# A change to a kernel

A Trainium2 kernel in raw Bass. Each change is traced through the code before it is run; then its result is given, and at the end why.

## The inputs

The reference program's inputs, by name, type and shape:

~~~text
x: float32 [4, 1024, 512]
cond_512: float32 [4, 256]
itok_BxS_0_999: int32 [4, 1024]
itok_BxS_0_4: int32 [4, 1024]
cond_64: float32 [4, 64]
fside_Bx32_0: float32 [4, 32]
mask_BxS_ik0: int32 [4, 1024]
L0_cond_k_aff_w: float32 [512, 256]
L0_cond_k_aff_b: float32 [512]
L0_cond_k_w: float32 [512, 512]
L0_cond_k_b: float32 [512]
L0_cond_o_aff_w: float32 [512, 256]
L0_cond_o_aff_b: float32 [512]
L0_cond_o_w: float32 [512, 512]
L0_cond_o_b: float32 [512]
L1_cond_pw_g: float32 [500, 512]
L1_cond_pw_b: float32 [500, 512]
L1_cond_cp_g: float32 [5, 512]
L1_cond_cp_b: float32 [5, 512]
L1_cond_tm_g: float32 [5, 512]
L1_cond_tm_b: float32 [5, 512]
L1_cond_ms_g: float32 [3, 512]
L1_cond_ms_b: float32 [3, 512]
L1_cond_mem_W1: float32 [256, 512]
L1_cond_mem_b1: float32 [512]
L1_cond_mem_W2: float32 [512, 512]
L1_cond_mem_b2: float32 [512]
L1_cond_mem_g: float32 [512]
L1_cond_mem_be: float32 [512]
L1_cond_noi_W1: float32 [64, 512]
L1_cond_noi_b1: float32 [512]
L1_cond_noi_W2: float32 [512, 512]
L1_cond_noi_b2: float32 [512]
L1_cond_noi_g: float32 [512]
L1_cond_noi_be: float32 [512]
L1_cond_res_W1: float32 [32, 512]
L1_cond_res_b1: float32 [512]
L1_cond_res_W2: float32 [512, 512]
L1_cond_res_b2: float32 [512]
L1_cond_res_g: float32 [512]
L1_cond_res_be: float32 [512]
L1_cond_int_W1: float32 [3072, 512]
L1_cond_int_b1: float32 [512]
L1_cond_int_W2: float32 [512, 512]
L1_cond_int_b2: float32 [512]
L1_cond_int_g: float32 [512]
L1_cond_int_be: float32 [512]
L1_cond_aw: float32 [6]
~~~

## The kernel

This version passes the check below. Parts that the changes do not touch are left out, as marked.

~~~python
import numpy as np
import concourse.bass as bass
from concourse import mybir
from contextlib import ExitStack
F32 = mybir.dt.float32
F32R = mybir.dt.float32r
BF16 = mybir.dt.bfloat16
F16 = mybir.dt.float16
I32 = mybir.dt.int32
U32 = mybir.dt.uint32
ALU = mybir.AluOpType
ACT = mybir.ActivationFunctionType
AX = mybir.AxisListType
NG = 32
NT = 16
# ... lines 16 to 26 left out
    def put(self, eng, fn, key=None, needs=(), dma=False):
        waits = []
        for n in needs:
            if n is not None and n[1] >= 0:
                waits.append(self.value[n])
        inc = None
        if key is not None:
            step = 16 if dma else 1
            name = "pro_" + eng if key[0] in PROLOGUE else key[0]
            assert self.owner.setdefault(name, eng) == eng, key
            self.count[name] = self.count.get(name, 0) + step
            self.value[key] = (name, self.count[name])
            inc = (name, step)
        self.items[eng].append((waits, fn, inc))
# ... lines 41 to 52 left out
def build(nc, A, out):
    Q = Queues()
    put = Q.put
    ctx = ExitStack()
    with ctx:
# ... lines 58 to 65 left out
        beint = sb("beint", [128, 512])
        biasT = sb("biasT", [128, 512], BF16)
        GT = {n: sb("G" + n, [128, 512], BF16) for n in "ths"}
        PT = sb("PT", [128, 512], BF16)
        w6 = sb("w6", [128, 6])
# ... lines 71 to 73 left out
        W1 = {(n, p): sb(f"W1{n}{p}", [128, 4, 512], F32R) for n in "xtsh" for p in "hl"}
        WL = {(n, p): sb(f"W{n}{p}", [128, 4, 512], F32R) for n in ("k", "o", "2") for p in "hl"}
# ... lines 76 to 80 left out
        mh = cst[:, 4:5]
# ... lines 82 to 103 left out
        with pro:
            psb = lambda n, s, d=F32: sb(n, s, d, pro)
            P = dict(
                h=psb("p_h", [128, 512]), hT=psb("p_hT", [128, 4, 128]),
                L0=psb("p_L0", [128, 4, 96]), L1=psb("p_L1", [128, 4, 96]), L2=psb("p_L2", [128, 4, 96]),
                t0=psb("p_t0", [128, 512]), t1=psb("p_t1", [128, 512]), t2=psb("p_t2", [128, 512]),
# ... lines 110 to 120 left out
        pgb = sb("pgb", [128, 1024])
# ... lines 122 to 126 left out
        def tok_bank():
            s = tok_n[0] % 2
            tok_n[0] += 1
            free, tok_free[s] = tok_free[s], None
            return s, ps[f"tok{s}"], free
        def xp_bank():
            s = xp_n[0] % 2
            xp_n[0] += 1
            free, xp_free[s] = xp_free[s], None
            return s, ps[f"xp{s}"], free
        y_n = [0]
        y_free = [(), ()]
        def y_buf():
            s = y_n[0] % 2
            y_n[0] += 1
            free, y_free[s] = y_free[s], None
            return s, ytmp[s], free
        slots = [(f"ring{i}", t) for i, t in enumerate(ring)]
        r_n = [0]
        r_free = {}
        r_use = {}
        def load_chunk(src, slot=None):
            if slot is None:
                slot = slots[r_n[0] % len(slots)]
                r_n[0] += 1
            name, t = slot
            n = r_use[name] = r_use.get(name, -1) + 1
            free, r_free[name] = r_free.get(name, ()), None
            put("sp", lambda e: e.dma_start(t, src), (name, n), free, dma=True)
            return name, t, (name, n)
# ... lines 157 to 162 left out
        def consts():
            put("sp", lambda e: e.dma_start(P["condT"][:, :, :], A["condT"]), ("c_cond", 0), dma=True)
            put("act", lambda e: e.dma_start(P["abc"][:, :, :], A["affb"]), ("c_abc", 0), dma=True)
            put("act", lambda e: e.dma_start(cst[:, :], A["cst"]), ("c_cst", 0), dma=True)
            put("act", lambda e: e.dma_start(ident[:, :], A["ident"]), ("c_id", 0), dma=True)
            put("act", lambda e: e.dma_start(P["t0"][:, :], A["rows_b"]), ("c_rb", 0), dma=True)
            put("act", lambda e: e.dma_start(selT[:, :, :], A["selT"]), ("c_sel", 0), dma=True)
            put("dve", lambda e: e.memset(eps5, 1e-5), ("c_eps", 0))
            put("dve", lambda e: e.memset(P["L2"][:, :, :], 0.0), ("c_z", 0))
            put("pool", lambda e: e.memset(BD12[:, :, :, :, :].bitcast(U32), 0), ("c_bd12", 0))
            put("pool", lambda e: e.memset(BD3[:, :, :, :].bitcast(U32), 0), ("c_bd3", 0))
            put("pool", lambda e: e.memset(ids[:, :], 0), ("c_ids", 0))
        def consts2():
            put("act", lambda e: e.dma_start(maskL[:, :], A["maskL"]), ("c_mL", 0), dma=True)
            put("act", lambda e: e.dma_start(maskR[:, :], A["maskR"]), ("c_mR", 0), dma=True)
            put("act", lambda e: e.dma_start(P["aw"][:, :], A["aw"].partition_broadcast(128)), ("c_aw", 0), dma=True)
            put("act", lambda e: e.dma_start(pidx[:, :], A["pidx"]), ("c_pidx", 0), dma=True)
            put("act", lambda e: e.dma_start(P["tabT"][:, :, :], A["tabT"]), ("c_tabT", 0), dma=True)
        def consts3():
            put("sp", lambda e: e.dma_start(gint[:, :], A["int_g"].partition_broadcast(128)), ("c_gi", 0), r_free["cgi"], dma=True)
            put("sp", lambda e: e.dma_start(beint[:, :], A["int_be"].partition_broadcast(128)), ("c_be", 0), r_free["cbe"], dma=True)
        def split3(src, dst, tag, needs):
# ... lines 185 to 205 stand in the diff
            put("dve", lambda e: e.tensor_reduce(small[:, 1:2], aw[:, :], axis=AX.X, op=ALU.max), ("wm", 0), [("c_aw", 0)])
            put("dve", lambda e: e.tensor_scalar(aw[:, :], aw[:, :], small[:, 1:2], None, ALU.subtract), ("ws", 0), [("wm", 0)])
            put("act", lambda e: e.activation(aw[:, :], aw[:, :], ACT.Exp), ("we", 0), [("ws", 0)])
            put("dve", lambda e: e.tensor_reduce(small[:, 2:3], aw[:, :], axis=AX.X, op=ALU.add), ("wd", 0), [("we", 0)])
            put("dve", lambda e: e.reciprocal(small[:, 3:4], small[:, 2:3]), ("wr", 0), [("wd", 0)])
            put("dve", lambda e: e.tensor_scalar(w6[:, :], aw[:, :], small[:, 3:4], None, ALU.mult), ("w6", 0), [("wr", 0)])
# ... lines 212 to 218 stand in the diff
            cs = [load_chunk(A[nm + "_affT"][st], aff_slots[L][st]) for st in range(2)]
            for kt in range(4):
                for st in range(2):
                    put("pe", lambda e, kt=kt, st=st: mm(
                        e, bank[:, kt * 4:kt * 4 + 4], cs[st][1][:, kt * 128:kt * 128 + 128], P["condT"][:, st, :], start=(kt == 0 and st == 0)),
                        ("sty", L) if (kt == 3 and st == 1) else None, [cs[st][2], ("c_cond", 0), *free])
            for c in cs:
                r_free[c[0]] = (("sty", L),)
            put("dve", lambda e: e.tensor_tensor(
                styl[:, L, :, :], bank[:, 0:16].rearrange("p (k b) -> p k b", b=4),
                P["abc"][:, L, :].unsqueeze(2).to_broadcast([128, 4, 4]), ALU.add), ("styl", L), [("sty", L), ("c_abc", 0)])
            xp_free[s] = (("styl", L),)
            put("dve", lambda e: e.tensor_tensor(P["st2"][:, L, :, :], styl[:, L, :, :], styl[:, L, :, :], ALU.mult), ("stsq", L), [("styl", L)])
        def demodulation(L):
            nm = "ko"[L]
            cs = kept[L] = [load_chunk(A[nm + "_wT"][kt], w_slots[L][kt]) for kt in range(4)]
            s, bank, free = xp_bank()
            for kt in range(4):
# ... lines 237 to 239 left out
                for ob in range(4):
                    put("pe", lambda e, y=y, kt=kt, ob=ob: mm(e, bank[:, ob * 4:ob * 4 + 4], y[:, ob * 128:ob * 128 + 128], P["st2"][:, L, kt, :], start=(kt == 0 and ob == 0)),
                        ("dmm", L * 4 + kt) if ob == 3 else None, [("wsq", L * 4 + kt), ("stsq", L), *free])
                y_free[ys] = (("dmm", L * 4 + kt),)
            v = P["v"][:, L, :]
            put("dve", lambda e: e.tensor_scalar(v, bank[:, 0:16], 1e-8, None, ALU.add), ("dme", L), [("dmm", L * 4 + 3)])
            xp_free[s] = (("dme", L),)
            put("pool", lambda e: e.tensor_tensor(dmT[:, L, :], v, mh.to_broadcast([128, 16]), ALU.pow), ("dmp", L), [("dme", L), ("c_cst", 0)])
        kept = {}
        def mod_rows(b, L):
            n = b * 2 + L
            s, bank, free = xp_bank()
            for ob in range(4):
                put("pe", lambda e, ob=ob: mm(e, bank[:, ob * 128:ob * 128 + 128], dmT[:, L, ob * 4 + b:ob * 4 + b + 1].to_broadcast([128, 128]), ident[:, :], start=(ob == 0)),
                    ("dbc", n) if ob == 3 else None, [("dmp", L), ("c_id", 0), *free])
            put("act", lambda e: e.copy(dmb[:, :], bank[:, :]), ("dmb", n), [("dbc", n), ("stt", 4 * n - 1)])
            xp_free[s] = (("dmb", n),)
        def mod_load(b, L, kts):
            for kt in kts:
                mod_chunk[b, L, kt] = kept[L][kt] if b == 0 else load_chunk(A["ko"[L] + "_wT"][kt])
        mod_chunk = {}
        def mod_weights(b, L, kts):
            nm = "ko"[L]
            n = b * 2 + L
            last_use = ("A", 8 * b - 1) if L == 0 else ("O", 8 * b - 1)
            ys_ = {}
            for kt in [*kts, None]:
                if kt is not None:
                    c = mod_chunk[b, L, kt]
                    ys, y, yf = y_buf()
                    ys_[kt] = ys, y
                    put("dve", lambda e, c=c, y=y, kt=kt: e.scalar_tensor_tensor(
                        out=y[:, :], in0=c[1], scalar=styl[:, L, kt, b:b + 1], in1=dmb[:, :], op0=ALU.mult, op1=ALU.mult),
                        ("stt", 4 * n + kt), [c[2], ("dmb", n), ("styl", L), *yf])
                    r_free[c[0]] = (("stt", 4 * n + kt),)
                    put("act", lambda e, y=y, kt=kt: e.copy(WL[nm, "h"][:, kt, :], y[:, :]), ("mwh", 4 * n + kt), [("stt", 4 * n + kt), last_use])
                kp = kts[-1] if kt is None else kt - 1
                if kp >= kts[0]:
                    ys, y = ys_[kp]
                    put("dve", lambda e, y=y, kt=kp: e.tensor_tensor(WL[nm, "l"][:, kt, :], y[:, :], WL[nm, "h"][:, kt, :].bitcast(F32), ALU.subtract),
                        ("mwl", 4 * n + kp), [("mwh", 4 * n + kp), last_use])
                    y_free[ys] = (("mwl", 4 * n + kp),)
            mw_done[b, L] = [("mwh", 4 * n + 3), ("mwl", 4 * n + 3)]
        mw_done = {}
        nw = [0]
        def split_weight(y, ykeys, H, Lo, kt, eng):
            i = nw[0]
            nw[0] += 1
            put("act", lambda e: e.copy(H[:, kt, :], y), ("wh", i), ykeys)
            put(eng, lambda e: e.tensor_tensor(Lo[:, kt, :], y, H[:, kt, :].bitcast(F32), ALU.subtract), ("wl", i), [("wh", i)])
            return (("wh", i), ("wl", i))
# ... lines 291 to 297 stand in the diff
        w2_done = [()]
        nets = [("mem", 0, (0, 1)), ("noi", 32, (2,)), ("res", 64, (3,))]
        def zeros(bank, i, needs):
            z0 = P["L2"][:, :, :].rearrange("p a b -> p (a b)")
            put("pe", lambda e: mm(e, bank[:, 0:384], z0[:, 0:128], z0, start=True), None, needs)
            put("pe", lambda e: mm(e, bank[:, 384:512], z0[:, 0:128], z0[:, 0:128]), ("mz", i))
        def mlp1():
            h, hT = P["h"], P["hT"]
            bank = ps["acc1"]
            zeros(bank, 0, [("c_z", 0)])
            for i, (n, r, cs_) in enumerate(nets):
                for j, ci in enumerate(cs_):
                    sl, c, key = load_chunk(A[n + "_w1"][j])
                    put("pe", lambda e, r=r, ci=ci, c=c: mm(e, bank[r:r + 4, :], P["condT"][:, ci, :], c), ("m1", i * 2 + j), [key])
# ... lines 312 to 318 stand in the diff
            s, bank2, free = xp_bank()
            for kt in range(4):
                put("pe", lambda e, kt=kt: e.transpose(bank2[:, kt * 128:kt * 128 + 128], h[:, kt * 128:kt * 128 + 128], ident[:, :]),
                    ("mt", kt), [("mh2", 0), ("c_id", 0), *free])
            put("act", lambda e: e.copy(hT[:, :, :].rearrange("p a b -> p (a b)"), bank2[:, :]), ("mhT", 0), [("mt", 3)])
            xp_free[s] = (("mhT", 0),)
            yield
        def mlp2():
            h, hT = P["h"], P["hT"]
            bank = ps["acc1"]
            zeros(bank, 1, [("mh", 0)])
            for i, (n, r, _) in enumerate(nets):
                for kt in range(4):
                    sl, c, key = load_chunk(A[n + "_w2"][kt])
                    put("pe", lambda e, r=r, kt=kt, c=c: mm(e, bank[r:r + 4, :], hT[:, kt, r:r + 4], c),
                        ("m2", i * 4 + kt), [key, ("mhT", 0)])
                    r_free[sl] = (("m2", i * 4 + kt),)
                    yield
            cv = [load_chunk(A["rows_v"][j]) for j in (1, 2, 3)]
            put("dve", lambda e: e.tensor_tensor(h[:, :], bank[:, :], cv[0][1], ALU.add), ("mv0", 0), [("m2", 11), cv[0][2], ("mt", 3)])
            r_free[cv[0][0]] = (("mv0", 0),)
            bs = small[:, 8:14]
            mv = small[:, 14:16]
            put("dve", lambda e: e.bn_stats(bs, h[:, :]), ("mv1", 0), [("mv0", 0)])
            put("dve", lambda e: e.bn_aggr(mv, bs), ("mv2", 0), [("mv1", 0)])
            put("pool", lambda e: e.tensor_tensor(small[:, 16:17], mv[:, 1:2], eps5, ALU.add), ("mv3", 0), [("mv2", 0), ("c_eps", 0)])
            put("pool", lambda e: e.tensor_tensor(small[:, 17:18], small[:, 16:17], mh, ALU.pow), ("mv4", 0), [("mv3", 0), ("c_cst", 0)])
            put("dve", lambda e: e.tensor_scalar(h[:, :], h[:, :], mv[:, 0:1], small[:, 17:18], ALU.subtract, ALU.mult), ("mv5", 0), [("mv4", 0)])
            put("dve", lambda e: e.tensor_tensor(h[:, :], h[:, :], cv[1][1], ALU.mult), ("mv6", 0), [("mv5", 0), cv[1][2]])
            r_free[cv[1][0]] = (("mv6", 0),)
            put("dve", lambda e: e.tensor_tensor(h[:, :], h[:, :], cv[2][1], ALU.add), ("mv7", 0), [("mv6", 0), cv[2][2]])
            r_free[cv[2][0]] = (("mv7", 0),)
            yield
            s, bank2, free = xp_bank()
            for kt in range(4):
                put("pe", lambda e, kt=kt: e.transpose(bank2[:, kt * 128:kt * 128 + 128], h[:, kt * 128:kt * 128 + 128], ident[:, :]),
                    ("mu", kt), [("mv7", 0), *free])
            put("act", lambda e: e.copy(hT[:, :, :].rearrange("p a b -> p (a b)"), bank2[:, :]), ("vT", 0), [("mu", 3), ("m2", 11)])
            xp_free[s] = (("vT", 0),)
            yield
        spec = [("m", 2, "hT", 0, 4, 64), ("n", 3, "hT", 32, 4, 64), ("r", 4, "hT", 64, 4, 64),
                ("t", 1, "tabT", 32, 5, 0), ("s", 5, "tabT", 64, 3, 32), ("h", 0, "tabT", 0, 5, 0)]
        block_of = {"h": 0, "t": 1, "m": 2, "n": 3, "r": 4, "s": 5}
        Pp = ps["acc0"]
# ... lines 363 to 369 stand in the diff
            return t
        def w1_ths(j, free, start=False):
            name = spec[j][0]
            t = table_rows(j, j - 3, free)
# ... lines 374 to 380 stand in the diff
        def w1_x():
            Ls = [table_rows(j, j, [("Pm", 4 * j + 3)]) for j in range(3)]
            for kt in range(4):
                xacc = (P["h"], P["t1"])[kt % 2]
                for j in range(3):
                    name, w = spec[j][:2]
                    sl, c, key = load_chunk(A["int_w1"][block_of[name] * 4 + kt])
                    i = 12 + kt * 3 + j
                    put("pe", lambda e, j=j, kt=kt, c=c: mm(e, Pp[0:96, :], Ls[j][:, kt, :], c), ("Pm", i), [key, ("lb", 3 * j + 2)])
                    if j == 0:
                        put("dve", lambda e, c=c, w=w, xacc=xacc: e.tensor_scalar(xacc[:, :], c, w6[:, w:w + 1], None, ALU.mult), ("xa", 3 * kt), [key, ("mu", 3), ("s3_6", 3), *xfree[kt % 2]])
                    else:
                        put("dve", lambda e, c=c, w=w, xacc=xacc: e.scalar_tensor_tensor(out=xacc[:, :], in0=c, scalar=w6[:, w:w + 1], in1=xacc[:, :], op0=ALU.mult, op1=ALU.add),
                            ("xa", 3 * kt + j), [key, ("xa", 3 * kt + j - 1)])
                    r_free[sl] = (("Pm", i), ("xa", 3 * kt + j))
                    yield
                xfree[kt % 2] = split_weight(xacc[:, :], [("xa", 3 * kt + 2)], W1["x", "h"], W1["x", "l"], kt, "pool")
# ... lines 398 to 404 stand in the diff
            yield
        xfree = [(), ()]
        w1_done = {}
        def load_x(g):
            put("sp", lambda e: e.dma_start(xraw[:, :, :], A["xT"][g]), ("ldx", g), [("xlo", g - 1), ("xhi", g - 1)], dma=True)
        def load_tok(g):
            s = g % 4
            put("sp", lambda e: e.dma_start(xb[s][:, :], A["x"][g * 128:g * 128 + 128, :]), (f"ldt{s}", g), [(f"out{s}", g - 4), *(r_free[f"cxb{s}"] if g in (2, 3) else [])], dma=True)
        def split_x(g):
            put("act", lambda e: e.copy(xhi[:, :, :], xraw[:, :, :]), ("xhi", g), [("ldx", g), ("A", g - 1)])
            put("pool", lambda e: e.tensor_tensor(xlo[:, :, :], xraw[:, :, :], xhi[:, :, :].bitcast(F32), ALU.subtract), ("xlo", g), [("xhi", g), ("ldx", g), ("A", g - 1)])
        qslot = {}
        def stage_A(g):
            s, bank, free = tok_bank()
            b = g // 8
            for kt in range(4):
                put("pe", lambda e, kt=kt: three(e, bank[:, :], xhi[:, kt, :], xlo[:, kt, :], WL["k", "h"][:, kt, :], WL["k", "l"][:, kt, :], kt == 0),
                    None, [("xhi", g), ("xlo", g), *mw_done[b, 0], *free])
            put("pe", lambda e: mm(e, bank[:, :], selT[:, 0, :], biasT[:, :]), ("A", g), [("c_sel", 0), ("s3_6", 0)])
            put("dve", lambda e: e.transpose(q[:, :].rearrange("p (t h) -> p h t", h=16), bank[:, :].rearrange("p (h t) -> p h t", h=16)),
                ("qT", g), [("A", g), ("q3", g - 1), ("q2", g - 1)])
            tok_free[s] = (("qT", g),)
        def stage_A1(g):
            put("act", lambda e: e.copy(q12[:, :, 0], q[:, :]), ("q1", g), [("qT", g), *q12_used(g)])
            put("pool", lambda e: e.tensor_tensor(q[:, :], q[:, :], q12[:, :, 0], ALU.subtract), ("qr", g), [("q1", g), ("qT", g)])
        def q12_used(g):
            return [("S", g - 1), ("VT", g - 1), ("bdq", g - 1)]
        def stage_A2(g):
            put("act", lambda e: e.copy(q12[:, :, 1], q[:, :]), ("q2", g), [("qr", g), *q12_used(g)])
            put("pool", lambda e: e.tensor_tensor(q3[:, :], q[:, :], q12[:, :, 1], ALU.subtract), ("q3", g), [("q2", g), ("S", g - 1), ("VT3", g - 1), ("bdq3", g - 1)])
        def stage_bdq(g):
            for i in range(4):
                r = slice(32 * i, 32 * i + 32)
                put("dve", lambda e, i=i, r=r: e.tensor_copy(BD12[r, :, i, :, :].rearrange("p g m t -> p g (m t)"), q12[r, :, :].rearrange("p (g m) t -> p g (m t)", g=16)),
                    ("bdq", g) if i == 3 else None, [("q1", g), ("q2", g), ("AV", g - 1), ("c_bd12", 0)])
            for i in range(4):
                r = slice(32 * i, 32 * i + 32)
                put("act", lambda e, i=i, r=r: e.copy(BD3[r, :, i, :], q3[r, :].rearrange("p (g m) -> p g m", g=16)),
                    ("bdq3", g) if i == 3 else None, [("q3", g), ("S", g - 1), ("c_bd3", 0)])
# ... lines 444 to 466 left out
        def stage_S1(g):
# ... lines 468 to 470 left out
            put("dve", lambda e: e.tensor_tensor(v(SE), v(att), mx.unsqueeze(2).to_broadcast([128, 16, 32]), ALU.subtract),
                ("sub", g), [("mx", g), ("aTr", g - 1), ("sty", 1)])
            put("act", lambda e: e.activation(SE[:, :], SE[:, :], ACT.Exp, scale=SCALE), ("exp", g), [("sub", g)])
        def stage_E(g):
            v = by_head
            put("dve", lambda e: e.transpose(ET[:, :], SE[:, :]), ("ET", g), [("exp", g), ("nT2", g - 1), ("sty", 1)])
            put("act", lambda e: e.copy(e12[:, :, 0], ET[:, :]), ("e1", g), [("ET", g), ("bde", g - 1)])
            put("dve", lambda e: e.tensor_reduce(den, v(SE), axis=AX.X, op=ALU.add), ("den", g), [("exp", g)])
            put("dve", lambda e: e.tensor_tensor(e12[:, :, 1], ET[:, :], e12[:, :, 0], ALU.subtract), ("e2", g), [("e1", g), ("ET", g), ("bde", g - 1)])
# ... lines 480 to 484 left out
        def stage_AV(g):
            att = ps["att1"]
            def run(e, j):
                c = slice(j * 32, j * 32 + 32)
                o = att[:, c]
                w1 = BD12[:, j, :, :, 0].rearrange("p a b -> p (a b)").bitcast(F16)
                w2 = BD12[:, j, :, :, 1].rearrange("p a b -> p (a b)").bitcast(F16)
                mm(e, o, w1, v12[:, c, 0], start=(j == 0))
                mm(e, o, w1, v12[:, c, 1])
                mm(e, o, w1, v3[:, c])
                mm(e, o, w2, v12[:, c, 0])
                return mm(e, o, w2, v12[:, c, 1])
            for j in range(16):
                put("pe", lambda e, j=j: run(e, j), ("AV", g) if j == 15 else None, [("bde", g), ("VT", g), ("VT3", g), ("norm", g - 1)])
            v = by_head
            put("dve", lambda e: e.tensor_tensor(v(SE), v(att), rden.unsqueeze(2).to_broadcast([128, 16, 32]), ALU.mult), ("norm", g), [("AV", g), ("rden", g), ("den", g), ("ET", g)])
            put("dve", lambda e: e.transpose(ET[:, :].rearrange("p (h g t) -> p g t h", h=16, t=2), SE[:, :]), ("nT", g), [("norm", g), ("e1", g), ("e2", g)])
            put("dve", lambda e: e.transpose(SE[:, :], ET[:, :]), ("nT2", g), [("nT", g)])
        def stage_aTr(g):
            s, bank, free = xp_bank()
            for c in range(4):
                put("pe", lambda e, c=c: e.transpose(bank[:, c * 128:c * 128 + 128], SE[:, c * 128:c * 128 + 128], ident[:, :]),
                    ("aTr", g) if c == 3 else None, [("nT2", g), ("c_id", 0), *free])
            v = bank[:, :].rearrange("p (c t) -> p c t", c=4)
            put("act", lambda e: e.copy(ahi[:, :, :], v), ("ahi", g), [("aTr", g), ("O", g - 1)])
            av_bank[g] = s, v
        av_bank = {}
        def stage_alo(g):
            s, v = av_bank[g]
            put("dve", lambda e: e.tensor_tensor(alo[:, :, :], v, ahi[:, :, :].bitcast(F32), ALU.subtract), ("alo", g), [("ahi", g), ("O", g - 1)])
            xp_free[s] = (("alo", g),)
# ... lines 516 to 518 left out
        def stage_O(g):
            s, bank, free = tok_bank()
# ... lines 521 to 535 left out
        def stage_v(g):
            pg, pb = pgb[:, 0:512], pgb[:, 512:1024]
# ... lines 538 to 551 left out
        def xpose(g, src, needs, key):
            s, bank, free = xp_bank()
# ... lines 554 to 566 left out
        def stage_x1T2(g):
            s, v, h = xt[g]
            k = g // 2
            put("dve", lambda e: e.tensor_tensor(op[0]["l"][:, :, h], v, op[0]["h"][:, :, h].bitcast(F32), ALU.subtract), ("oxl", g), [("oxh", g), ("W2", 2 * k - 1)])
            xp_free[s] = (("oxl", g),)
            put("pool", lambda e: e.tensor_tensor(xb[g % 4][:, :], xb[g % 4][:, :], beint[:, :], ALU.add), ("xbe", g), [("xTr", g), ("z", g), ("b1", g), ("c_be", 0)])
        def stage_zT(g):
            s, v = xpose(g, z, [("z", g)], ("zTr", g))
            put("act", lambda e: e.copy(zT[:, :, half(g)], v), ("zT", g), [("zTr", g), ("prod_s", g - 2), ("prod_t", g - 2), *pro_end])
            xp_free[s] = (("zT", g),)
        def stage_uT(g):
            s, v = xpose(g, pgb, [("u", g)], ("uTr", g))
            put("act", lambda e: e.copy(uT[:, :, :], v), ("uT", g), [("uTr", g), ("prod_h", g - 1), *pro_end])
            xp_free[s] = (("uT", g),)
        def one_hot(k):
            rd = [("oh", k - 1)]
            t = slice(k * 256, k * 256 + 256)
            for i, nm in enumerate(("cid", "sid", "bid")):
                put("sp", lambda e, i=i, nm=nm: e.dma_start(ids[32 * i:32 * i + 32, :], A[nm][t].partition_broadcast(32)),
                    ("ids", k * 3 + i), [*rd, ("c_ids", 0)], dma=True)
        def one_hot2(k):
            s = k % 2
            used = [("W1x1", k - 2), ("Gs", 2 * k - 3), ("Gh", 2 * k - 3)]
            put("dve", lambda e: e.tensor_scalar(OH[s][:, :], ids[:, :], cst[:, 0:1], None, ALU.is_equal), ("oh", k), [("ids", k * 3 + 2), ("c_cst", 0), *used])
        def product(g, name):
            k = g // 2
            s, bank, free = xp_bank()
            tab = GT[name]
            nG = {"t": 0, "s": 1, "h": 2}[name]
            for c in range(4):
                put("pe", lambda e, c=c: mm(e, bank[:, c * 128:c * 128 + 128], tab[:, c * 128:c * 128 + 128], OH[k % 2][:, half(g)], start=(c == 0)),
                    ("G" + name, g) if c == 3 else None, [("oh", k), ("s3_6", 1 + nG), *free])
            pr[name, g] = s, bank
        pr = {}
        def product2(g, name, src, srckey, slot, freekeys):
# ... lines 602 to 604 left out
            put("dve", lambda e: e.tensor_tensor(yv, src, bank[:, :].rearrange("p (c t) -> p c t", c=4), ALU.mult), ("prod_" + name, g), [("G" + name, g), srckey, *yf])
            xp_free[s] = (("prod_" + name, g),)
            h = half(g)
            put("act", lambda e: e.copy(op[slot]["h"][:, :, h], yv), (f"o{name}h", g), [("prod_" + name, g), *freekeys])
            put("pool", lambda e: e.tensor_tensor(op[slot]["l"][:, :, h], yv, op[slot]["h"][:, :, h].bitcast(F32), ALU.subtract), (f"o{name}l", g), [(f"o{name}h", g), *freekeys])
# ... lines 610 to 612 left out
        def stage_s(g):
            product2(g, "s", zT[:, :, half(g)], ("zT", g), 0, [("W1x1", g // 2)])
# ... lines 615 to 617 left out
        def stage_W1(k, name, pair):
            acc = ps[f"acc{pair}"]
            o = op[slot_of[name]]
            needs = [(f"o{name}h", 2 * k + 1), (f"o{name}l", 2 * k + 1), *w1_done[name]]
            for j in range(2):
                m = 2 * pair + j
                dst = acc[:, j * 256:j * 256 + 256]
                ms = slice(m * 128, m * 128 + 128)
                if name == "x":
                    put("pe", lambda e, j=j, dst=dst, ms=ms: mm(e, dst, PT[:, ms], OH[k % 2][:, :], start=(j == 0)), None,
                        [("sil", 2 * (k - 1) + pair), ("oh", k), ("s3_6", 4), ("mv0", 0)])
                for kt in range(4):
                    put("pe", lambda e, kt=kt, dst=dst, ms=ms: three(e, dst, W1[name, "h"][:, kt, ms], W1[name, "l"][:, kt, ms], o["h"][:, kt, :], o["l"][:, kt, :], False),
                        (f"W1{name}{pair}", k) if (j == 1 and kt == 3) else None, needs)
        def stage_silu(k, pair):
# ... lines 633 to 638 left out
            put("act", lambda e: e.copy(hv("h"), y[:, :]), ("ash", n), [("sil", n), ("W1s1", k)])
            sil[n] = ys, y, hv
        sil = {}
        def stage_silu2(k, pair):
            n = 2 * k + pair
            ys, y, hv = sil[n]
            put("dve", lambda e: e.tensor_tensor(hv("l"), y[:, :], hv("h").bitcast(F32), ALU.subtract), ("asl", n), [("ash", n), ("W1s1", k)])
            y_free[ys] = (("asl", n),)
        def stage_W2(g):
            k = g // 2
            s, bank, free = tok_bank()
            for m in range(4):
                put("pe", lambda e, m=m: three(e, bank[:, :], op[0]["h"][:, m, half(g)], op[0]["l"][:, m, half(g)], WL["2", "h"][:, m, :], WL["2", "l"][:, m, :], m == 0),
                    None, [("ash", 2 * k + 1), ("asl", 2 * k + 1), *w2_done[0], *free])
# ... lines 653 to 655 left out
            put("pool", lambda e: e.tensor_tensor(rs3[:, 0:1], mv3[:, 1:2], eps5, ALU.add), ("r3a", g), [("a3", g), ("r3", g - 1)])
            put("pool", lambda e: e.tensor_tensor(rs3[:, 1:2], rs3[:, 0:1], mh, ALU.pow), ("r3", g), [("r3a", g), ("fin", g - 1)])
            ys, y, yf = y_buf()
            put("dve", lambda e: e.scalar_tensor_tensor(out=y[:, :], in0=bank[:, :], scalar=mv3[:, 0:1], in1=gint[:, :], op0=ALU.subtract, op1=ALU.mult),
                ("w", g), [("a3", g), ("c_gi", 0), *yf])
            tok_free[s] = (("w", g),)
            w_tile[g] = ys, y
        w_tile = {}
        def stage_out(g):
            xs = xb[g % 4]
            ys, y = w_tile[g]
            put("dve", lambda e: e.scalar_tensor_tensor(out=xs[:, :], in0=y[:, :], scalar=rs3[:, 1:2], in1=xs[:, :], op0=ALU.mult, op1=ALU.add),
                ("fin", g), [("w", g), ("r3", g), ("xbe", g)])
            y_free[ys] = (("fin", g),)
            put("sp", lambda e: e.dma_start(out[g * 128:g * 128 + 128, :], xs[:, :]), (f"out{g % 4}", g), [("fin", g)], dma=True)
# ... lines 671 to 682 stand in the diff
            yield from table_P()
        work = tables()
        def steps(n):
            for _ in range(n):
                next(work, None)
        all_kt = range(4)
        consts()
        style(0)
        demodulation(0)
        load_x(0)
        consts2()
        split_x(0)
        bias_table()
# ... lines 696 to 720 stand in the diff
            front, back, more = k < NT, k > 0, k < NT - 1
            next_mod = more and (a + 2) % 8 == 0
            this_mod = front and k and a % 8 == 0
            if front:
                stage_S(a)
# ... lines 726 to 743 stand in the diff
            if back:
                stage_W1(k - 1, "x", 0)
                stage_zT(pb)
                stage_v(pb)
                product(pb, "t")
                stage_t(pb)
                stage_v2(pb)
                stage_W1(k - 1, "x", 1)
                stage_u(pb)
# ... lines 753 to 780 stand in the diff
                    one_hot(k + 1)
                elif k:
                    one_hot2(k)
            if back:
                stage_W1(k - 1, "t", 1)
# ... lines 786 to 792 stand in the diff
                stage_uT(pb)
            if front:
                gather(a)
            if back:
                product(pb, "h")
                stage_h(pb)
# ... lines 799 to 810 stand in the diff
                stage_v2(a)
                if more:
# ... lines 813 to 828 stand in the diff
            if back:
                stage_W1(k - 1, "s", 1)
            if front:
                stage_zT(a)
            if back:
                stage_W1(k - 1, "h", 0)
                stage_silu(k - 1, 0)
            if front:
                stage_uT(a)
                gather(b)
            if back:
                stage_silu2(k - 1, 0)
                stage_W1(k - 1, "h", 1)
                stage_silu(k - 1, 1)
                stage_silu2(k - 1, 1)
            if front:
                stage_AV(b)
                product(a, "t")
                stage_t(a)
            if back:
                stage_W2(pa)
            if front:
                stage_aTr(b)
                stage_alo(b)
            if back:
                stage_out(pa)
            if front:
                if more:
                    stage_bdq(a + 2)
            if back:
                stage_W2(pb)
                stage_out(pb)
# ... lines 861 to 863 left out
            if front:
# ... lines 865 to 868 left out
                stage_x1T2(a)
                stage_z(b)
                if next_mod:
                    mod_load((a + 2) // 8, 1, (0, 1))
        for s in range(4):
            put("sp", None, None, [(f"out{s}", NG - 4 + s)])
# ... lines 875 to 877 left out
        def _(e):
            Q.emit("sp", e, sems)
# ... lines 880 to 892 left out
def kernel(**inp):
    import ml_dtypes
    import concourse.bacc as bacc
    from concourse.bass_utils import run_bass_kernel_spmd
# ... lines 897 to 927 left out
    arr["rows_p"] = rows((64, np.tile(L1("int_b1"), (4, 1))))
# ... lines 929 to 959 left out
    A = {n: nc.dram_tensor("in_" + n, a.shape, mybir.dt.from_np(a.dtype), kind="ExternalInput").ap() for n, a in arr.items()}
# ... lines 961 to 964 left out
~~~

## The check

Each version is built for the chip and then run in the instruction-level simulator with its race detector on. The run must end, and the outputs must be finite and agree with the reference within bounds. A version can fail by a data race, a semaphore race, a deadlock, NaN or inf, wrong values, a read of memory that it has not written, or a refusal by the build. The simulator fills memory that was never written with NaN and refuses most reads of bytes that still belong to an earlier tile.

## Change 1, to the kernel above

~~~diff
--- before.py
+++ after.py
@@ -185,21 +185,22 @@
             a, b = P["t1"], P["t2"]
             p1, p2 = b[:, 0:256].bitcast(BF16), b[:, 256:512].bitcast(BF16)
             k = lambda i: (f"s3_{i}", tag)
-            put("dve", lambda e: e.tensor_copy(p1, src), k(0), list(needs) + [("s3_5", tag - 1)])
-            put("dve", lambda e: e.tensor_tensor(src, src, p1, ALU.subtract), k(1), [k(0)])
+            put("act", lambda e: e.copy(p1, src), k(0), list(needs) + [("s3_5", tag - 1)])
+            put("dve", lambda e: e.tensor_tensor(src, src, p1, ALU.subtract), k(1), [k(0), *needs])
             put("dve", lambda e: e.tensor_scalar(a[:, :], p1, cst[:, 1:2], None, ALU.mult), k(2), [k(0), ("c_cst", 0), ("s3_6", tag - 1)])
-            put("dve", lambda e: e.tensor_copy(p2, src), k(3), [k(1)])
+            put("act", lambda e: e.copy(p2, src), k(3), [k(1)])
             put("dve", lambda e: e.tensor_tensor(src, src, p2, ALU.subtract), k(4), [k(3)])
             put("dve", lambda e: e.scalar_tensor_tensor(out=a[:, :], in0=p2, scalar=cst[:, 2:3], in1=a[:, :], op0=ALU.mult, op1=ALU.add), k(5), [k(2), k(3)])
             put("dve", lambda e: e.scalar_tensor_tensor(out=dst, in0=src, scalar=cst[:, 3:4], in1=a[:, :], op0=ALU.mult, op1=ALU.add), k(6), [k(4), k(5)])
         def bias_table():
             split3(P["t0"][:, :], biasT[:, :], 0, [("c_rb", 0)])
+            r_free["ct0"] = (("s3_6", 0),)
         def g_table(n):
             name, w = (("t", 1), ("s", 5), ("h", 0))[n]
-            put("sp", lambda e: e.dma_start(P["t0"][:, :], A["rows_" + name]), ("gl", n), [("s3_6", n)], dma=True)
-            put("dve", lambda e: e.tensor_scalar(P["t0"][:, :], P["t0"][:, :], w6[:, w:w + 1], None, ALU.mult),
-                ("gw", n), [("gl", n), ("w6", 0)])
-            split3(P["t0"][:, :], GT[name][:, :], 1 + n, [("gw", n)])
+            sl, c, key = load_chunk(A["rows_" + name])
+            put("dve", lambda e: e.tensor_scalar(c, c, w6[:, w:w + 1], None, ALU.mult), ("gw", n), [key, ("w6", 0)])
+            split3(c, GT[name][:, :], 1 + n, [("gw", n)])
+            r_free[sl] = (("s3_6", 1 + n),)
             yield
         def weights_softmax():
             aw = P["aw"]
@@ -212,7 +213,7 @@
         aff_slots = ((None, None), (("cSE", SE[:, :]), ("cET", ET[:, :])))
         more_slots = [("cgi", gint[:, :]), ("cbe", beint[:, :])]
         w_slots = ((("cr0", P["r0"][:, :]), ("cr1", P["r1"][:, :]), ("cxb2", xb[2][:, :]), ("cxb3", xb[3][:, :])),
-                   (("pgb0", pgb[:, 0:512]), ("pgb1", pgb[:, 512:1024]), ("cz", z[:, :]), ("ph", P["h"][:, :])))
+                   (("pgb0", pgb[:, 0:512]), ("pgb1", pgb[:, 512:1024]), ("cz", z[:, :]), ("ct0", P["t0"][:, :])))
         def style(L):
             nm = "ko"[L]
             s, bank, free = xp_bank()
@@ -291,7 +292,7 @@
         def w2_weights():
             for kt in range(4):
                 cs, c, key = load_chunk(A["int_w2"][kt])
-                rd = split_weight(c, [key], WL["2", "h"], WL["2", "l"], kt, ("dve", "pool")[kt % 2])
+                rd = split_weight(c, [key], WL["2", "h"], WL["2", "l"], kt, "pool")
                 r_free[cs] = rd
                 w2_done[0] = [*w2_done[0], *rd]
                 yield
@@ -312,7 +313,7 @@
                     r_free[sl] = (("m1", i * 2 + j),)
                     yield
             cv = load_chunk(A["rows_v"][0])
-            put("dve", lambda e: e.tensor_tensor(h[:, :], bank[:, :], cv[1], ALU.add), ("mh", 0), [("m1", 4), cv[2], ("stt", 7)])
+            put("dve", lambda e: e.tensor_tensor(h[:, :], bank[:, :], cv[1], ALU.add), ("mh", 0), [("m1", 4), cv[2]])
             r_free[cv[0]] = (("mh", 0),)
             put("act", lambda e: e.activation(h[:, :], h[:, :], ACT.Silu), ("mh2", 0), [("mh", 0)])
             yield
@@ -363,7 +364,7 @@
         def table_rows(j, slot, free):
             name, w, src, c0, n, base = spec[j]
             t = P[f"L{slot}"]
-            put("dve", lambda e: e.memset(t[:, :, :], 0.0), ("lz", j), free)
+            put("pool", lambda e: e.memset(t[:, :, :], 0.0), ("lz", j), free)
             for rep in range(3):
                 put("dve", lambda e, rep=rep: e.tensor_scalar(t[:, :, base + 8 * rep:base + n + 8 * rep], P[src][:, :, c0:c0 + n], w6[:, w:w + 1], None, ALU.mult),
                     ("lb", 3 * j + rep), [("lz", j), ("w6", 0), ("vT", 0) if src == "hT" else ("c_tabT", 0)])
@@ -374,7 +375,7 @@
             for kt in range(4):
                 sl, c, key = load_chunk(A["int_w1"][block_of[name] * 4 + kt])
                 put("pe", lambda e, kt=kt, c=c: mm(e, Pp[0:96, :], t[:, kt, :], c, start=(start and kt == 0)), ("Pm", (j - 3) * 4 + kt), [key, ("lb", 3 * j + 2)])
-                rd = split_weight(c, [key], W1[name, "h"], W1[name, "l"], kt, ("dve", "pool")[kt % 2])
+                rd = split_weight(c, [key], W1[name, "h"], W1[name, "l"], kt, "pool")
                 r_free[sl] = (("Pm", (j - 3) * 4 + kt), *rd)
                 w1_done[name] = [*w1_done.get(name, ()), *rd]
                 yield
@@ -398,7 +399,7 @@
                 w1_done["x"] = [*w1_done.get("x", ()), *xfree[kt % 2]]
         def table_P():
             t0 = P["t0"]
-            put("sp", lambda e: e.dma_start(t0[:, :], A["rows_p"]), ("pb", 0), [("s3_6", 3)], dma=True)
+            put("sp", lambda e: e.dma_start(t0[:, :], A["rows_p"]), ("pb", 0), [("stt", 7)], dma=True)
             put("dve", lambda e: e.tensor_tensor(t0[0:96, :], t0[0:96, :], Pp[0:96, :], ALU.add), ("pbs", 0), [("pb", 0), ("Pm", 23)])
             yield
             split3(t0[:, :], PT[:, :], 4, [("pbs", 0), *xfree[1]])
@@ -671,12 +672,12 @@
         pro_end = []
         def tables():
             yield from mlp1()
+            yield from mlp2()
+            yield from w1_ths(3, [], start=True)
+            yield from w1_ths(4, [])
             yield from g_table(0)
-            yield from w1_ths(3, [], start=True)
-            yield from mlp2()
-            yield from w1_ths(4, [])
+            yield from w1_ths(5, [("mz", 1)])
             yield from g_table(1)
-            yield from w1_ths(5, [("mz", 1)])
             yield from g_table(2)
             yield from w1_x()
             yield from w2_weights()
@@ -696,25 +697,29 @@
         mod_rows(0, 0)
         mod_load(0, 0, all_kt)
         mod_weights(0, 0, all_kt)
+        one_hot(0)
+        one_hot2(0)
+        slots[:] = [*more_slots, *slots, *w_slots[0]]
+        steps(5)
         stage_A(0)
         style(1)
+        steps(1)
         stage_A1(0)
         stage_A2(0)
         demodulation(1)
-        slots.extend([*more_slots, *w_slots[0]])
         load_x(1)
+        one_hot(1)
         for g in range(2):
             load_tok(g)
-        one_hot(0)
         weights_softmax()
+        steps(3)
         stage_bdq(0)
         stage_V(0)
         split_x(1)
         mod_rows(0, 1)
         mod_load(0, 1, all_kt)
+        steps(3)
         mod_weights(0, 1, all_kt)
-        one_hot2(0)
-        one_hot(1)
         for k in range(NT + 1):
             a, b = 2 * k, 2 * k + 1
             pa, pb = a - 2, a - 1
@@ -726,18 +731,23 @@
                 if back:
                     stage_x1T(pb)
                 stage_S1(a)
+                if back:
+                    stage_x1T2(pb)
                 stage_A(b)
                 stage_A1(b)
                 if back:
-                    stage_x1T2(pb)
                     if this_mod:
                         mod_rows(a // 8, 1)
                         mod_weights(a // 8, 1, (0, 1))
                         mod_load(a // 8, 1, (2, 3))
+                if next_mod:
+                    mod_load((a + 2) // 8, 0, (0, 1))
                 stage_E(a)
                 stage_A2(b)
                 if more:
                     load_x(a + 2)
+                if this_mod:
+                    mod_weights(a // 8, 1, (2, 3))
             else:
                 stage_x1T(pb)
                 stage_x1T2(pb)
@@ -753,28 +763,29 @@
                 product(pa, "s")
                 stage_s(pa)
             else:
-                steps(12)
-            if front:
-                if next_mod:
-                    mod_load((a + 2) // 8, 0, (0, 1))
-                if this_mod:
-                    mod_weights(a // 8, 1, (2, 3))
-                stage_AV(a)
-            if back:
-                product(pb, "s")
-                stage_s(pb)
-                stage_W1(k - 1, "t", 0)
-            if front:
-                stage_aTr(a)
-                stage_bdq(b)
-                stage_alo(a)
+                steps(7)
+            if front:
                 if next_mod:
                     mod_rows((a + 2) // 8, 0)
                     mod_weights((a + 2) // 8, 0, (0, 1))
                     mod_load((a + 2) // 8, 0, (2, 3))
+                stage_AV(a)
+            if back:
+                product(pb, "s")
+                stage_s(pb)
+                stage_W1(k - 1, "t", 0)
+            if not back:
+                steps(4)
+            if front:
+                stage_aTr(a)
+                stage_bdq(b)
+                stage_alo(a)
                 if more:
                     split_x(a + 2)
-                    load_x(b + 2)
+                    if k:
+                        load_x(b + 2)
+                if next_mod:
+                    mod_weights((a + 2) // 8, 0, (2, 3))
                 stage_V(b)
                 if more and k:
                     one_hot2(k)
@@ -786,7 +797,7 @@
                 product(pa, "h")
                 stage_h(pa)
             else:
-                steps(8)
+                steps(3)
             if front:
                 stage_O(a)
             if back:
@@ -799,12 +810,10 @@
             if front:
                 stage_z(a)
                 stage_v(a)
-                if next_mod:
-                    mod_weights((a + 2) // 8, 0, (2, 3))
                 if more:
                     stage_A(a + 2)
             if not back:
-                steps(8)
+                steps(6)
             if front:
                 stage_S(b)
                 stage_S1(b)
@@ -813,16 +822,20 @@
                     stage_A1(a + 2)
             if back:
                 stage_W1(k - 1, "s", 0)
+            if not back:
+                steps(12)
             if front:
                 stage_E(b)
                 stage_u(a)
                 if more:
+                    if not k:
+                        load_x(b + 2)
                     stage_A2(a + 2)
                     split_x(b + 2)
             if not back:
                 steps(100)
                 pro_end.extend([("Pm", 23), ("s3_6", 4), ("wl", nw[0] - 1), ("wh", nw[0] - 1), ("wl", nw[0] - 2), *r_free["cr0"], *r_free["cr1"], ("dmp", 1)])
-                del slots[2:]
+                slots[:] = slots[2:4]
                 consts3()
                 load_tok(2)
                 load_tok(3)
~~~

### Trace

1. Hunks in order.
 - `split3`: `s3_0` and `s3_3` move from DVE to ACT; `s3_1` also waits `*needs`. Buffers t1, t2 (p1/p2), src.
 - `bias_table`: sets `r_free["ct0"]`. `g_table`: uses a chunk slot instead of t0, dropping `("gl", n)`.
 - `w_slots[1][3]`: `ph` (P["h"]) becomes `ct0` (P["t0"]).
 - `w2_weights`, `w1_ths`: low split always on pool. `mh` loses `("stt", 7)`. `lz` moves to pool.
 - `table_P`: the DMA waits `("stt", 7)` instead of `("s3_6", 3)`.
 - `tables()`: mlp2 goes right after mlp1; the g tables come later.
 - Prologue: `one_hot`/`one_hot2` earlier, `slots` reordered, steps(5), (1), (3), (3) added.
 - Main loop: `stage_x1T2(pb)`, `mod_load`, `mod_rows`, `mod_weights` and `load_x(b + 2)` move; step counts change; `slots[:] = slots[2:4]`.

2. Can a reordering deadlock or name a missing key? `waits.append(self.value[n])` resolves at put time, so every wait names an earlier put. Program order is therefore a valid order for all the queues, and no wait cycle can form. What remains is a missing key at build time, a slot whose free list is `None`, or a lost ordering.

3. `split3` across engines. p1 is overwritten by ACT `s3_0(t)`, which waits `s3_5(t-1)`. `s3_5` waits `s3_2` and `s3_3`, and `s3_3` waits `s3_1`, so both p1 readers have finished.
 p2 is overwritten by ACT `s3_3(t)`, waiting only `s3_1(t)`. Its old readers are `s3_4(t-1)` and `s3_5(t-1)`. Could `s3_4(t-1)` still be reading? `s3_6(t-1)` waits `[k(4), k(5)]` on the same DVE queue, ahead of `s3_1(t)`. The Trainium skill gives VectorE a strict FIFO queue, so `s3_1(t)` starts only after that wait was met.

4. t1 and src in `split3`. `s3_2` writes t1 after `k(0)` and `s3_6(t-1)`. For tag 4, `k(0)` waits `*xfree[1]`, the wh/wl readers of t1. `s3_1` writes src after `k(0)` has read it. The new operands are an ACT copy of fp32 SBUF into a bf16 SBUF view, which are ordinary operands there. Any rounding difference is carried in the residual subtraction.

5. t0's lifetime. rows_b arrives under `c_rb`; split tag 0 reads and rewrites it, ending in `s3_6`, which waits `k(4)` and `k(5)`. `r_free["ct0"] = (("s3_6", 0),)` gates the load in demodulation(1). Readers of the chunk are the squares and `stt 7`. `stt 7` waits `dmb 1`, which follows dbc, dmp 1, dme 1, dmm 7 and `wsq 7`. The `pb` DMA waits `stt 7`, put by `mod_weights(0, 1, all_kt)` before the loop. The g tables no longer touch t0, so the dropped `("s3_6", 3)` guarded nothing that remains.

6. `mh` without `("stt", 7)`: does anything else hold P["h"]? Its only chunk role was `ph`, now gone. The first writer is `mh`, with no prior reader. In w1_x, xacc h waits `("mu", 3)`, and t1 waits `("s3_6", 3)`, put because `g_table(2)` precedes w1_x.

7. Slots. Style(0) advances r_n to 2. The new list is cgi, cbe, ring entries, cr0, cr1, cxb2, cxb3. With a ring of two, the first mlp1 loads take indices 2 to 6: ring0, ring1, cr0, cr1, cxb2. ring0 waits `sty 0`; cr0, cr1 and cxb2 wait `stt 0`, 1 and 2, set since mod_weights(0, 0) is put just before. mlp2 begins with cxb3 (`stt 3`), then cgi and cbe with empty free lists. The ring length is in left-out lines; both `del slots[2:]` and `slots[2:4]` retain the first two ring entries. All chunk users refill `r_free` before the slot returns: mlp2 holds at most three rows_v chunks out of eight. By the end of steps(100), `r_free` for cr0, cr1, cgi, cbe, cxb2 and cxb3 is a tuple.

8. Steps by count. mlp1 yields 4 + 1 + 1 = 6, so steps(5) ends after `mh2`, and steps(1) puts the transposes after style(1) freed its xp bank. steps(3) + (3) put six m2 chunks. steps(7) puts six more and the normalisation. The next steps(4), before `stage_aTr(a)`, starts with `vT` and then w1_ths(3). The `lb` puts there need `w6`, put by weights_softmax in the prologue, and `c_tabT`, put by consts2. steps(100) finishes the rest, ahead of `product(a, "t")` and `stage_zT(a)`.

9. mlp2 early: `zeros(bank, 1, [("mh", 0)])` reuses acc1 after `mh` reads it. hT is overwritten by `vT` after `m2 11`. L2 stays zero until `("mz", 1)`, which gates the j=5 memset.

10. `lz` on pool. For w1_x slots 0 to 2 the waits are `Pm 3`, `Pm 7`, `Pm 11`, the last readers of each L. `lb` then waits `lz` and Pm waits the last `lb`. Pool writes SBUF here, never PSUM.

11. Pool splits: `wl` waits `wh`, and r_free carries both. `pro_end` names the last two `wl`; all now sit on one engine under one count, so the overlay guard keeps its meaning.

12. In-place `gw` on a chunk: it waits the load key and w6. The slot is freed by `s3_6(1+n)`, which transitively follows `s3_0`, `s3_1` and `s3_4`. No other load can arrive in between.

13. `one_hot(0)`, `one_hot2(0)` early: ids wait `c_ids`, and oh waits `ids 2` and `c_cst`. `one_hot(1)` waits `("oh", 0)`, already put, so the shared ids count cannot run ahead of its reader. At k=1, `one_hot2(1)` reads it.

14. Main loop, k=3 (a=6): mod_load(1,0,(0,1)) fills the ring, mod_rows waits `stt 7`, and weights wait `A 7`, put by `stage_A(b)` above. mod_load (2,3) waits stt 8 and 9; weights (2,3) precede `stage_A(8)`. k=4: weights (1,1,(2,3)) follow their load and the (0,1) pair, which already names `O 7`. k=7 repeats with stt 14 and 15. No W2 or silu tile holds a `y_buf` entry at these points, and aTr's xp bank is not yet taken at mod_rows. The k=15 trip has `more` false.

15. `load_x(b + 2)`: at k=0 it follows split_x(2), so `xlo 2` and `xhi 2` exist; `split_x(b + 2)` follows it. For k≥1 its place after split_x(a + 2) is likewise valid. `stage_x1T2(pb)` passes only stage_A(b) and stage_A1(b), which produce none of its keys, and frees its bank sooner.

16. Weighing: no printed line leaves a buffer unordered or a key undefined. The riskiest new access is ACT's p2 write in `s3_3`, closed by `s3_6` waiting `k(4)` ahead of the next `s3_1` on DVE; the t0 reuse is closed by `stt 7`. Left-out step lines and the key lists are the residual risk. The expected outcome is a pass.

Verdict before the run: it passes the check (chance of passing: 86 in 100).

### Result

The version passed the check.

## Why change 1 passed

A near version failed with a data race:

~~~text
RaceCondition: Single-core race (core 0)
READ(beint) without proper synchronization with prior op WRITE(beint) that updates s_cbe to 112, but this READ only waited on s_cbe >= 96. The prior op is SDMA packets on HWDGE queue of SP (qSPDynamicHW) engines 0,1,2,3,4,5,6,7,8,9,10,11,12,13,14,15 (#99 on engine 0).
Prior Instruction I-263 :  SP DMACopy out=[dt.float32@beint_set:[[512, 128], [1, 512]]] in=[dt.float32@in_k_wT_set:[[512, 128], [1, 512]]] queue=qSPDynamicHW mode=Copy oob_is_err=True cce_op=AluOpType.bypass single_packet=False ant_dge_precooked=True  update:S[s_cbe]+=16
[cut]
~~~

From that version to this one:

~~~diff
--- before.py
+++ after.py
@@ -836,5 +836,5 @@
                 steps(100)
                 pro_end.extend([("Pm", 23), ("s3_6", 4), ("wl", nw[0] - 1), ("wh", nw[0] - 1), ("wl", nw[0] - 2), *r_free["cr0"], *r_free["cr1"], ("dmp", 1)])
-                del slots[2:]
+                slots[:] = slots[2:4]
                 consts3()
                 load_tok(2)
~~~

The change puts `more_slots` first: `slots[:] = [*more_slots, *slots, *w_slots[0]]`. Entries 0 and 1 are now `gint` and `beint`, which `consts3` refills with `int_g` and `int_be`. The cut after the prologue must therefore drop those two. `slots[:] = slots[2:4]` keeps entries 2 and 3 instead, ring entries if the left-out ring holds two.

The near version still had `del slots[2:]`, so cgi and cbe stayed as chunk slots. Recounted with eight slots, the table loads take indices 2 to 52 (5 + 15 + 12 + 3 + 12 + 4 = 51). Six of them hit cbe (9, 17, 25, 33, 41, 49), giving 6 × 16 = 96. Index 53 modulo 2 is 1, cbe again. It is the first load of `mod_load(1, 0, (0, 1))`: the message's `in_k_wT` copy into `beint`, raising `s_cbe` to 112.

The cut message does not name the reader. It is likely `xbe`, which waits `("c_be", 0)` and nothing later on that slot; 96 reaches it through `r_free["cbe"]` in `consts3`. The old kernel had the ring first, so there `del slots[2:]` was right. The deciding rule comes from code and message: a buffer with a new permanent owner must leave the chunk rotation.

On a chip. No chip run of this version is shown, and a pass in the simulator leaves that open.

The trace in hindsight. The forecast was right. Step 7 decided it: it lists the new order and says both cuts "retain the first two ring entries". That holds with each cut applied to its own version's list; `del slots[2:]` on the new list would keep cgi and cbe. The step never states what follows if it did, and step 16 ranks the p2 write as riskier.

Step 7's ring of two rests on left-out lines. Step 14's claim about `y_buf` partly does too, since the end of `product2` is not printed.

The pass settles, for the simulator, the doubts over `split3`, t0 and the moved loads.

To carry over. When a change reorders a list of reusable buffers, recheck every later slice or delete by position against the new order, and confirm that buffers about to hold permanent data are the ones dropped.
